# A change to a kernel

A Trainium2 kernel in Tile for eight cores. Each change is traced through the code before it is run; then its result is given, and at the end why.

## The inputs

From the reference program:

~~~python
kernel_name = 'mk_prb_d1_jaxref_r4_c44b06'
~~~

The reference program's inputs, by name, type and shape, before any split over the cores:

~~~text
L0_attn_x: bfloat16 [2, 2048, 256]
L0_attn_W_Q: bfloat16 [16, 64, 256]
L0_attn_b_Q: bfloat16 [16, 64]
L0_attn_W_K: bfloat16 [16, 64, 256]
L0_attn_b_K: bfloat16 [16, 64]
L0_attn_W_V: bfloat16 [16, 64, 256]
L0_attn_b_V: bfloat16 [16, 64]
L0_attn_W_O: bfloat16 [16, 256, 64]
L0_attn_b_O: bfloat16 [256]
L0_ffn_router_weight: bfloat16 [32, 256]
L0_ffn_e_score_correction_bias: bfloat16 [32]
L0_ffn_gate_up_proj: bfloat16 [32, 256, 256]
L0_ffn_down_proj: bfloat16 [32, 256, 128]
L0_ffn_shared_gate: bfloat16 [512, 256]
L0_ffn_shared_up: bfloat16 [512, 256]
L0_ffn_shared_down: bfloat16 [256, 512]
~~~

## The kernel

This version passes the check below.

~~~python
import numpy as np
import ml_dtypes
import concourse.bass as bass
import concourse.tile as tile
from concourse import mybir
from concourse.kernels.custom_comms.mesh import (
    tile_mesh_allgather_device,
    tile_mesh_alltoall_device,
    tile_mesh_reducescatter_device,
)
BF = mybir.dt.bfloat16
F32 = mybir.dt.float32
I32 = mybir.dt.int32
ALU = mybir.AluOpType
ACTF = mybir.ActivationFunctionType
AX = mybir.AxisListType
GROUPS = [list(range(8))]
ROW = 288
ONES2 = float(np.array([0x3F803F80], np.uint32).view(np.float32)[0])
def input_shard_spec():
    heads = ("core_a", "core_b")
    every = ("core_a", "core_b", "hbm")
    return {
        "L0_attn_W_Q": (heads, None, None),
        "L0_attn_W_K": (heads, None, None),
        "L0_attn_W_V": (heads, None, None),
        "L0_attn_b_Q": (heads, None),
        "L0_attn_b_K": (heads, None),
        "L0_ffn_gate_up_proj": (every, None, None),
        "L0_ffn_down_proj": (every, None, None),
    }
def _consts():
    bf = ml_dtypes.bfloat16
    p = np.arange(128)
    ident = np.eye(128)
    same = (p[:, None] // 64) == (p[None, :] // 64)
    tri = (same & (p[:, None] <= p[None, :])).astype(np.float32)
    e = p // 32
    pre = ((e[:, None] == e[None, :]) & (p[:, None] < p[None, :])).astype(np.float32)
    alle = (e[:, None] == e[None, :]).astype(np.float32)
    cbf = np.stack([ident, tri, pre, alle], axis=1).astype(bf)
    j = (p % 32) // 8
    r = p % 8
    base = r * 8 + j * 2
    cf = np.zeros((128, 28), np.float32)
    cf[:, 0] = base
    cf[:, 1] = base + 1
    cf[:, 2] = 4096 + p
    cf[:, 4:20] = (np.arange(16)[None, :] % 4) * 128 + p[:, None]
    for k in range(4):
        cf[:, 20 + k] = e == k
        cf[:, 24 + k] = -1.0 * (e == k)
    return cbf, cf
def kernel(tc: tile.TileContext, ins: dict, outs: list) -> None:
    nc = tc.nc
    out = outs[0]
    x = ins["L0_attn_x"]
    cbf_np, cf_np = _consts()
    cbf_d = nc.inline_tensor(cbf_np, name="cbf_const")
    cf_d = nc.inline_tensor(cf_np, name="cf_const")
    tab_mine = nc.dram_tensor("tab_mine", [512, ROW], BF)
    tab_all = nc.dram_tensor("tab_all", [4096, ROW], BF)
    part_d = nc.dram_tensor("part_d", [4096 + 128, 256], BF)
    rout_d = nc.dram_tensor("rout_d", [512, 256], BF)
    from contextlib import ExitStack
    ctx = ExitStack()
    sb = ctx.enter_context(tc.sbuf_pool(name="sb", bufs=1))
    wk = ctx.enter_context(tc.sbuf_pool(name="wk", bufs=2))
    pp = ctx.enter_context(tc.psum_pool(name="pp", bufs=1))
    ET = mybir.EngineType
    def ps_s():
        return pp.tile([128, 512], F32, name="ps_s", tag="s", bufs=5)
    def ps_r(dt=F32, n=512):
        return pp.tile([128, n], dt, name="ps_r", tag="r", bufs=3)
    ps_st = ps_mi = ps_r
    with ctx, nc.allow_non_contiguous_dma(reason="small loads"), tc.manual_schedule(
        engines={ET.PE, ET.Activation, ET.DVE, ET.Pool, ET.SP}
    ):
        def load_T(eng, name, src, rows, cols):
            t = sb.tile([128, cols // 128, rows], BF, name=name)
            eng.dma_start_transpose(out=t[:], in_=src)
            return t
        pid = nc.sync.partition_id()
        xf = x.rearrange("b t d -> (b t) d")
        xt = []
        for c in range(4):
            t = sb.tile([128, 4, 256], BF, name=f"xt{c}")
            nc.sync.dma_start(
                out=t[:],
                in_=xf[bass.ds(pid % 2 * 2048 + c * 512, 512), :].rearrange("(t p) d -> p t d", p=128),
            )
            xt.append(t)
        wkT = load_T(nc.scalar, "wkT", ins["L0_attn_W_K"].rearrange("h k d -> (h k) d"), 256, 256)
        wqT = load_T(nc.scalar, "wqT", ins["L0_attn_W_Q"].rearrange("h k d -> (h k) d"), 256, 256)
        wvT = load_T(nc.scalar, "wvT", ins["L0_attn_W_V"].rearrange("h k d -> (h k) d"), 256, 256)
        cb = sb.tile([128, 4, 128], BF, name="cb")
        nc.gpsimd.dma_start(out=cb[:], in_=cbf_d[:, :, :])
        ident, tri, pre_m, alle = cb[:, 0, :], cb[:, 1, :], cb[:, 2, :], cb[:, 3, :]
        bqk = sb.tile([128, 4], BF, name="bqk")
        nc.gpsimd.dma_start(out=bqk[:, 2:4], in_=ins["L0_attn_b_K"].rearrange("(a h) k -> (h k) a", a=2))
        nc.gpsimd.dma_start(out=bqk[:, 0:2], in_=ins["L0_attn_b_Q"].rearrange("(a h) k -> (h k) a", a=2))
        pidg = nc.gpsimd.partition_id()
        xo = sb.tile([128, 4, 256], BF, name="xo")
        for b in range(2):
            nc.sync.dma_start(
                out=xo[b * 64:(b + 1) * 64, :, :],
                in_=x[b, :, :].rearrange("(j r p) d -> r p j d", r=8, p=64)[bass.ds(pid, 1), :, :, :].rearrange("r p j d -> (r p) j d"),
            )
        cf = sb.tile([128, 28], F32, name="cf")
        nc.sync.dma_start(out=cf[:], in_=cf_d[:, :])
        eb = sb.tile([128, 32], BF, name="eb")
        nc.sync.dma_start(out=eb[:], in_=ins["L0_ffn_e_score_correction_bias"][:].unsqueeze(0).broadcast_to([128, 32]))
        rwT = load_T(nc.sync, "rwT", ins["L0_ffn_router_weight"][:, :], 32, 256)
        wo_n = sb.tile([128, 2, 16, 64], BF, name="wo_n")
        for dt_ in range(2):
            nc.sync.dma_start(
                out=wo_n[:, dt_, :, :],
                in_=ins["L0_attn_W_O"][:, dt_ * 128:(dt_ + 1) * 128, :].rearrange("h d k -> d h k"),
            )
        sgT = load_T(nc.sync, "sgT", ins["L0_ffn_shared_gate"][:, :], 512, 256)
        suT = load_T(nc.sync, "suT", ins["L0_ffn_shared_up"][:, :], 512, 256)
        sdT = load_T(nc.sync, "sdT", ins["L0_ffn_shared_down"][:, :], 256, 512)
        guT = load_T(nc.sync, "guT", ins["L0_ffn_gate_up_proj"].rearrange("e o h -> (e o) h"), 1024, 256)
        dnT = load_T(nc.sync, "dnT", ins["L0_ffn_down_proj"].rearrange("e h i -> (e h) i"), 1024, 128)
        woT = sb.tile([128, 8, 256], BF, name="woT")
        for dt_ in range(2):
            nc.sync.dma_start_transpose(
                out=woT[:, :, dt_ * 128:(dt_ + 1) * 128],
                in_=wo_n[:, dt_, :, :].rearrange("p h k -> p (h k)"),
            )
        bv = sb.tile([128, 8], BF, name="bv")
        nc.sync.dma_start(out=bv[:], in_=ins["L0_attn_b_V"].rearrange("(a h) k -> (h k) a", a=8))
        bo = sb.tile([128, 256], BF, name="bo")
        nc.sync.dma_start(out=bo[:], in_=ins["L0_attn_b_O"][:].unsqueeze(0).broadcast_to([128, 256]))
        wz = sb.tile([128, 512], BF, name="wz")
        nc.gpsimd.memset(wz[:], 0.0)
        def warm_pe(n, w=512):
            for _ in range(n):
                for k in range(2):
                    ps = ps_s()
                    nc.tensor.matmul(out=ps[:, 0:w], lhsT=wz[:, 0:128], rhs=wz[:, 0:w], start=True, stop=True)
        warm_pe(10)
        QA = [sb.tile([128, 2048], BF, name=f"QA{h}") for h in range(4)]
        KA = [sb.tile([128, 2048], BF, name=f"KA{h}") for h in range(4)]
        V = sb.tile([128, 16, 4, 65], BF, name="V")
        for h in range(4):
            lo = (1 - h % 2) * 64
            nc.vector.memset(QA[h][lo:lo + 64, :].bitcast(F32), 0.0)
            nc.gpsimd.memset(KA[h][lo:lo + 64, :].bitcast(F32), ONES2)
        mcols = [sb.tile([128, 128], BF, name=f"mcol{k}") for k in range(6)]
        for t in mcols:
            nc.gpsimd.memset(t[:], 0.0)
        nc.gpsimd.memset(V[:, :, :, 64:65], 1.0)
        zt = sb.tile([128, 256], BF, name="zt")
        nc.gpsimd.memset(zt[:], 0.0)
        nc.sync.dma_start(
            out=part_d[:, :].rearrange("(n p) c -> p n c", p=128),
            in_=zt[:].unsqueeze(1).broadcast_to([128, 33, 256]),
        )
        iota5 = sb.tile([128, 512], F32, name="iota5")
        nc.gpsimd.iota(iota5[:], [[1, 512]], base=0, channel_multiplier=0, allow_small_or_imprecise_dtypes=True)
        warm = sb.tile([128, 1], F32, name="warm")
        nc.vector.memset(warm[:], 1.0)
        eps = sb.tile([128, 1], F32, name="eps")
        nc.vector.memset(eps[:], 1e-5)
        nc.scalar.activation(out=warm[:], in_=warm[:], func=ACTF.Sqrt)
        bqf = sb.tile([128, 4], F32, name="bqf")
        bq8 = sb.tile([128, 2], F32, name="bq8")
        nc.gpsimd.tensor_copy(out=bqf[:], in_=bqk[:])
        nc.gpsimd.tensor_scalar(out=bq8[:], in0=bqf[:, 0:2], scalar1=0.125, scalar2=None, op0=ALU.mult)
        def ln_stats(src, nm):
            st = wk.tile([128, 4, 6], F32, name=f"st_{nm}", tag="lnst")
            mv = sb.tile([128, 4, 2], F32, name=f"mv_{nm}")
            for i in range(4):
                nc.vector.bn_stats(out=st[:, i, :], in_=src[:, i, :])
            for i in range(4):
                nc.vector.bn_aggr(out=mv[:, i, :], in_=st[:, i, :])
            rs = sb.tile([128, 4], F32, name=f"rs_{nm}")
            nc.scalar.activation(out=rs[:], in_=mv[:, :, 1], func=ACTF.Sqrt, bias=eps[:, 0:1])
            return mv, rs
        xnT = [sb.tile([128, 2, 512], BF, name=f"xnT{c}") for c in range(4)]
        def ln_chunk(c, mv, rs):
            nc.vector.reciprocal(out=rs[:], in_=rs[:])
            xn = wk.tile([128, 4, 256], BF, name="xn")
            for i in (3, 0, 1, 2):
                (nc.gpsimd if i == 3 else nc.vector).tensor_scalar(
                    out=xn[:, i, :], in0=xt[c][:, i, :], scalar1=mv[:, i, 0:1], scalar2=rs[:, i:i + 1],
                    op0=ALU.subtract, op1=ALU.mult,
                )
            pt = ps_st(BF, 1024)
            for dt_ in range(2):
                for i in range(4):
                    nc.tensor.transpose(
                        out=pt[:, dt_ * 512 + i * 128: dt_ * 512 + (i + 1) * 128],
                        in_=xn[:, i, dt_ * 128:(dt_ + 1) * 128], identity=ident,
                    )
            return pt
        def kq_mm(ps, wT, c, pr):
            for dt_ in range(2):
                nc.tensor.matmul(
                    out=ps, lhsT=wT[:, dt_, pr * 128:(pr + 1) * 128], rhs=xnT[c][:, dt_, :],
                    start=dt_ == 0, stop=dt_ == 1,
                )
        def k_evac(ps, c, pr, split=False):
            for par in range(2):
                rows = slice(par * 64, par * 64 + 64)
                if split and par:
                    nc.vector.tensor_scalar(
                        out=KA[2 * pr + par][rows, c * 512:(c + 1) * 512], in0=ps[rows],
                        scalar1=bqf[rows, 2 + pr:3 + pr], scalar2=None, op0=ALU.add,
                    )
                    continue
                nc.scalar.activation(
                    out=KA[2 * pr + par][rows, c * 512:(c + 1) * 512], in_=ps[rows], func=ACTF.Identity,
                    bias=bqf[rows, 2 + pr:3 + pr], scale=1.0,
                )
        def q_evac(ps, c, pr, split=False):
            for par in range(2):
                rows = slice(par * 64, par * 64 + 64)
                if split and par:
                    nc.vector.tensor_scalar(
                        out=QA[2 * pr + par][rows, c * 512:(c + 1) * 512], in0=ps[rows],
                        scalar1=0.125, scalar2=bq8[rows, pr:pr + 1], op0=ALU.mult, op1=ALU.add,
                    )
                    continue
                nc.scalar.activation(
                    out=QA[2 * pr + par][rows, c * 512:(c + 1) * 512], in_=ps[rows], func=ACTF.Identity,
                    bias=bq8[rows, pr:pr + 1], scale=0.125,
                )
        def k_pair(c, pr):
            ps = ps_mi()
            kq_mm(ps[:], wkT, c, pr)
            k_evac(ps[:], c, pr, True)
        def q_pair(c, pr):
            ps = ps_mi()
            kq_mm(ps[:], wqT, c, pr)
            q_evac(ps[:], c, pr, True)
        def v_half(c, hf, ps):
            for k in range(2):
                i = hf * 2 + k
                for dt_ in range(2):
                    nc.tensor.matmul(
                        out=ps[:, k * 256:(k + 1) * 256], lhsT=xnT[c][:, dt_, i * 128:(i + 1) * 128],
                        rhs=wvT[:, dt_, :], start=dt_ == 0, stop=dt_ == 1,
                    )
            nc.scalar.activation(
                out=V[:, c * 4 + hf * 2:c * 4 + hf * 2 + 2, :, 0:64],
                in_=ps.rearrange("p (t h k) -> p t h k", t=2, h=4), func=ACTF.Copy,
            )
        stages = [(c, pr) for c in range(4) for pr in range(2)]
        items = [(s, qt) for s in range(8) for qt in range(4)]
        NI = len(items)
        mxs = {}
        def unit(t, kc):
            s, qt = items[t]
            c, pr = stages[s]
            q0 = c * 512 + qt * 128
            if kc == 0:
                mxs[t] = wk.tile([128, 2, 4], F32, name="mx", bufs=6)
            ps = [ps_s(), ps_s()]
            for k in range(2):
                h = 2 * pr + (1 - k)
                rows = slice((1 - k) * 64, (1 - k) * 64 + 64)
                nc.tensor.matmul(
                    out=ps[k][:], lhsT=QA[h][rows, q0:q0 + 128], rhs=KA[h][rows, kc * 512:(kc + 1) * 512],
                    start=True, stop=True,
                )
            for k in range(2):
                nc.vector.tensor_reduce(out=mxs[t][:, k, kc:kc + 1], in_=ps[k][:], axis=AX.X, op=ALU.max)
        def fin_max(t):
            s, qt = items[t]
            c, pr = stages[s]
            q0 = c * 512 + qt * 128
            mc = mcols[t % 6]
            nc.vector.tensor_reduce(
                out=mc[:].rearrange("p (a b) -> p a b", a=2)[:, :, 0], in_=mxs[t][:], axis=AX.X, op=ALU.max, negate=True)
            if t < 2:
                return
            nc.sync.dma_start(out=QA[2 * pr][64:65, q0:q0 + 128], in_=mc[:, 64:65])
            nc.sync.dma_start(out=QA[2 * pr + 1][0:1, q0:q0 + 128], in_=mc[:, 0:1])
        def fin_pe(t):
            if t >= 2:
                return
            s, qt = items[t]
            c, pr = stages[s]
            q0 = c * 512 + qt * 128
            pt = ps_mi(BF, 128)
            nc.tensor.transpose(out=pt[:], in_=mcols[t % 6][:], identity=ident)
            nc.scalar.activation(out=QA[2 * pr][64:65, q0:q0 + 128], in_=pt[64:65, :], func=ACTF.Copy)
            nc.scalar.activation(out=QA[2 * pr + 1][0:1, q0:q0 + 128], in_=pt[0:1, :], func=ACTF.Copy)
        sts = {}
        avs = {}
        pts = {}
        Ons = {}
        def st_step(g):
            t, k = divmod(g, 8)
            s, qt = items[t]
            c, pr = stages[s]
            h = 2 * pr + k // 4
            q0 = c * 512 + qt * 128
            ps = ps_st()
            for m in range(4):
                kt = (k % 4) * 4 + m
                nc.tensor.matmul(
                    out=ps[:, m * 128:(m + 1) * 128], lhsT=KA[h][:, kt * 128:(kt + 1) * 128],
                    rhs=QA[h][:, q0:q0 + 128], start=True, stop=True,
                )
            pt = wk.tile([128, 512], BF, name="pt", bufs=12)
            nc.scalar.activation(out=pt[:], in_=ps[:], func=ACTF.Exp)
            pts[g] = pt
        def av_burst(j, steps=range(4)):
            t, par = divmod(j, 2)
            s, qt = items[t]
            c, pr = stages[s]
            h = 2 * pr + par
            if steps[0] == 0:
                avs[j] = ps_r(F32, 65)
            av = avs[j]
            for i in steps:
                pt = pts.pop(4 * j + i)
                for m in range(4):
                    kt = i * 4 + m
                    nc.tensor.matmul(
                        out=av[:], lhsT=pt[:, m * 128:(m + 1) * 128], rhs=V[:, kt, h, :],
                        start=kt == 0, stop=kt == 15,
                    )
            if steps[-1] == 3:
                av_fin(t, par, avs.pop(j))
        a2a_src = [sb.tile([128, 8, 64], BF, name=f"a2s{s}") for s in range(8)]
        a2a_dst = [sb.tile([128, 8, 64], BF, name=f"a2d{s}") for s in range(8)]
        avcs = {}
        def av_fin(t, par, av):
            s, qt = items[t]
            if par == 0:
                avcs[t] = wk.tile([128, 2, 65], F32, name="avc")
            avc = avcs[t]
            nc.scalar.activation(out=avc[:, par, :], in_=av[:], func=ACTF.Copy)
            if par == 0:
                return
            rl = wk.tile([128, 2], F32, name="rl")
            nc.vector.reciprocal(out=rl[:], in_=avc[:, :, 64])
            if qt == 0:
                Ons[s] = wk.tile([128, 4, 2, 64], BF, name="On")
            nc.gpsimd.tensor_tensor(
                out=Ons[s][:, qt, :, :], in0=avc[:, :, 0:64],
                in1=rl[:].unsqueeze(2).broadcast_to([128, 2, 64]), op=ALU.mult,
            )
        def a2a(s):
            pt = ps_mi(BF, 512)
            On = Ons.pop(s)
            for qt in range(4):
                nc.tensor.transpose(
                    out=pt[:, qt * 128:(qt + 1) * 128], in_=On[:, qt, :, :].rearrange("p a b -> p (a b)"), identity=ident)
            nc.scalar.activation(out=a2a_src[s][:].rearrange("p r t -> p (r t)"), in_=pt[:], func=ACTF.Copy)
            tile_mesh_alltoall_device(tc, a2a_dst[s][:], a2a_src[s][:], replica_groups=GROUPS)
        sh = {}
        xnf = wk.tile([128, 4, 256], F32, name="xnf", tag="ev")
        tab = sb.tile([128, 4, ROW], BF, name="tab")
        xlo = sb.tile([128, 4, 256], BF, name="xlo")
        xoT = sb.tile([128, 2, 512], BF, name="xoT")
        xlT = sb.tile([128, 2, 512], BF, name="xlT")
        mr = sb.tile([128, 8, 16], BF, name="mr")
        pre = sb.tile([128, 4, 256], F32, name="pre")
        def own_ln():
            mv, rs = stat
            nc.vector.reciprocal(out=rs[:], in_=rs[:])
            for i in range(4):
                nc.gpsimd.tensor_scalar(
                    out=xnf[:, i, :], in0=xo[:, i, :], scalar1=mv[:, i, 0:1], scalar2=rs[:, i:i + 1],
                    op0=ALU.subtract, op1=ALU.mult,
                )
            nc.gpsimd.tensor_copy(out=tab[:, :, 0:256], in_=xnf[:])
            nc.gpsimd.tensor_tensor(out=xlo[:], in0=xnf[:], in1=tab[:, :, 0:256], op=ALU.subtract)
        def own_T(src, dst):
            pt = ps_mi(BF, 1024)
            for dt_ in range(2):
                for i in range(4):
                    nc.tensor.transpose(
                        out=pt[:, dt_ * 512 + i * 128: dt_ * 512 + (i + 1) * 128],
                        in_=src[:, i, dt_ * 128:(dt_ + 1) * 128], identity=ident,
                    )
            nc.scalar.activation(out=dst[:, 0, :], in_=pt[:, 0:512], func=ACTF.Copy)
            nc.vector.tensor_copy(out=dst[:, 1, :], in_=pt[:, 512:1024])
        def router():
            plg = ps_mi(F32, 128)
            for i in range(4):
                n = 0
                for src in (xoT, xlT):
                    for dt_ in range(2):
                        nc.tensor.matmul(
                            out=plg[:, i * 32:(i + 1) * 32], lhsT=src[:, dt_, i * 128:(i + 1) * 128],
                            rhs=rwT[:, dt_, :], start=n == 0, stop=n == 3,
                        )
                        n += 1
            sc = sb.tile([128, 4, 32], F32, name="sc")
            nc.scalar.activation(out=sc[:].rearrange("p a b -> p (a b)"), in_=plg[:], func=ACTF.Tanh, scale=0.5)
            nc.gpsimd.tensor_scalar(out=sc[:], in0=sc[:], scalar1=0.5, scalar2=0.5, op0=ALU.mult, op1=ALU.add)
            scb = sb.tile([128, 4, 32], F32, name="scb")
            nc.gpsimd.tensor_tensor(out=scb[:], in0=sc[:], in1=eb[:].unsqueeze(1).broadcast_to([128, 4, 32]), op=ALU.add)
            mx8 = sb.tile([128, 4, 8], F32, name="mx8")
            for i in range(4):
                nc.vector.max(out=mx8[:, i, :], in_=scb[:, i, :])
            msk = sb.tile([128, 4, 32], F32, name="msk")
            for i in range(4):
                nc.gpsimd.tensor_scalar(out=msk[:, i, :], in0=scb[:, i, :], scalar1=mx8[:, i, 7:8], scalar2=None, op0=ALU.is_ge)
            mk = sb.tile([128, 8, 4, 4], BF, name="mk")
            nc.gpsimd.tensor_copy(out=mk[:], in_=msk[:].rearrange("p j (s e) -> p s j e", s=8))
            wt = sb.tile([128, 4, 32], F32, name="wt")
            nc.gpsimd.tensor_tensor(out=wt[:], in0=sc[:], in1=msk[:], op=ALU.mult)
            sh["wt"] = wt
            tile_mesh_alltoall_device(tc, mr[:], mk[:].rearrange("p s j e -> p s (j e)"), replica_groups=GROUPS)
        def router2():
            wt = sh.pop("wt")
            wsum = sb.tile([128, 4], F32, name="wsum")
            nc.vector.tensor_reduce(out=wsum[:], in_=wt[:], axis=AX.X, op=ALU.add)
            nc.vector.tensor_scalar(out=wsum[:], in0=wsum[:], scalar1=1e-20, scalar2=0.4, op0=ALU.add, op1=ALU.mult)
            nc.vector.reciprocal(out=wsum[:], in_=wsum[:])
            nc.gpsimd.tensor_tensor(out=tab[:, :, 256:288], in0=wt[:], in1=wsum[:].unsqueeze(2).broadcast_to([128, 4, 32]), op=ALU.mult)
            nc.gpsimd.dma_start(out=tab_mine[:, :].rearrange("(j p) f -> p j f", p=128), in_=tab[:])
            tile_mesh_allgather_device(tc, tab_all[:, :], tab_mine[:, :], replica_groups=GROUPS)
        hs = sb.tile([128, 4, 512], BF, name="hs")
        xb = sb.tile([128, 4, 256], F32, name="xb")
        def sh_bias():
            bvb = sb.tile([128, 8, 128], BF, name="bvb")
            nc.gpsimd.tensor_copy(out=bvb[:], in_=bv[:].unsqueeze(2).broadcast_to([128, 8, 128]))
            sh["bvb"] = bvb
        def sh_bias2():
            bias_o = sb.tile([128, 256], F32, name="bias_o")
            bvb = sh.pop("bvb")
            ps = ps_mi(F32, 256)
            for k in range(8):
                nc.tensor.matmul(out=ps[:], lhsT=bvb[:, k, :], rhs=woT[:, k, :], start=k == 0, stop=k == 7)
            nc.vector.tensor_tensor(out=bias_o[:], in0=ps[:], in1=bo[:], op=ALU.add)
            nc.gpsimd.tensor_tensor(out=xb[:], in0=xo[:], in1=bias_o[:].unsqueeze(1).broadcast_to([128, 4, 256]), op=ALU.add)
        def sh_gate(si):
            pg = ps_mi()
            for dt_ in range(2):
                nc.tensor.matmul(out=pg[:], lhsT=sgT[:, dt_, si * 128:(si + 1) * 128], rhs=xoT[:, dt_, :], start=dt_ == 0, stop=dt_ == 1)
            th = wk.tile([128, 512], BF, name="th2")
            nc.scalar.activation(out=th[:], in_=pg[:], func=ACTF.Tanh, scale=0.5)
            a = wk.tile([128, 512], BF, name="sa", tag="eg2")
            nc.vector.tensor_scalar(out=a[:], in0=pg[:], scalar1=0.5, scalar2=None, op0=ALU.mult)
            nc.gpsimd.tensor_tensor(out=th[:], in0=th[:], in1=a[:], op=ALU.mult)
            nc.gpsimd.tensor_tensor(out=a[:], in0=th[:], in1=a[:], op=ALU.add)
            sh[si] = a
        def sh_up(si):
            pu = ps_mi()
            for dt_ in range(2):
                nc.tensor.matmul(out=pu[:], lhsT=suT[:, dt_, si * 128:(si + 1) * 128], rhs=xoT[:, dt_, :], start=dt_ == 0, stop=dt_ == 1)
            u = wk.tile([128, 512], BF, name="eu")
            nc.scalar.activation(out=u[:], in_=pu[:], func=ACTF.Copy)
            nc.gpsimd.tensor_tensor(out=hs[:, si, :], in0=sh.pop(si)[:], in1=u[:], op=ALU.mult)
        def sh_down(i2):
            py = ps_mi()
            for k in range(2):
                i = i2 * 2 + k
                for si in range(4):
                    nc.tensor.matmul(out=py[:, k * 256:(k + 1) * 256], lhsT=hs[:, si, i * 128:(i + 1) * 128], rhs=sdT[:, si, :], start=si == 0, stop=si == 3)
            nc.vector.tensor_tensor(
                out=pre[:, i2 * 2:i2 * 2 + 2, :].rearrange("p a b -> p (a b)"), in0=py[:],
                in1=xb[:, i2 * 2:i2 * 2 + 2, :].rearrange("p a b -> p (a b)"), op=ALU.add)
        idx_g = sb.tile([128, 16], I32, name="idx_g")
        idx_s = sb.tile([128, 16], I32, name="idx_s")
        ext = sb.tile([128, 2, 68], BF, name="ext")
        cnt = sb.tile([128, 2], BF, name="cnt")
        lsb = sb.tile([128, 128], BF, name="lsb")
        ge = sb.tile([128, 2, 2, 512], BF, name="ge")
        exm = sb.tile([128, 2, 4, 2, 68], BF, name="exm")
        r16 = sb.tile([128, 16, 68], F32, name="r16")
        def pos1():
            mperm = sb.tile([128, 4, 4, 8], BF, name="mperm")
            nc.vector.tensor_copy(out=mperm[:], in_=mr[:].rearrange("p r (j e) -> p e j r", e=4))
            pl = ps_mi(F32, 128)
            nc.tensor.matmul(out=pl[:], lhsT=tri, rhs=mperm[:].rearrange("p e j r -> p (e j r)"), start=True, stop=True)
            nc.vector.tensor_copy(out=lsb[:], in_=pl[:])
        def pos2():
            plt = ps_mi(BF, 128)
            nc.tensor.transpose(out=plt[:], in_=lsb[:], identity=ident)
            nc.vector.tensor_copy(out=ext[:, :, 0:64], in_=plt[:].rearrange("p (b t) -> p b t", b=2))
            nc.vector.tensor_copy(out=cnt[:], in_=ext[:, :, 63])
        def pos3():
            pT = ps_mi(F32, 4)
            nc.tensor.matmul(out=pT[:, 0:2], lhsT=pre_m, rhs=cnt[:], start=True, stop=True)
            nc.tensor.matmul(out=pT[:, 2:3], lhsT=alle, rhs=cnt[:, 0:1], start=True, stop=True)
            ts = sb.tile([128, 4], F32, name="ts")
            nc.vector.tensor_copy(out=ts[:, 0:3], in_=pT[:, 0:3])
            nc.vector.tensor_tensor(out=ts[:, 1:2], in0=ts[:, 1:2], in1=ts[:, 2:3], op=ALU.add)
            te = sb.tile([128, 2], F32, name="te")
            nc.vector.tensor_tensor(out=te[:], in0=ts[:, 0:2], in1=cnt[:], op=ALU.add)
            tse = sb.tile([128, 2, 2], F32, name="tse")
            nc.vector.tensor_scalar(out=tse[:, 0, :], in0=ts[:, 0:2], scalar1=512.0, scalar2=None, op0=ALU.min)
            nc.vector.tensor_scalar(out=tse[:, 1, :], in0=te[:], scalar1=512.0, scalar2=None, op0=ALU.min)
            nc.vector.tensor_copy(out=ext[:, :, 64], in_=tse[:, 0, :])
            nc.vector.tensor_tensor(out=ext[:, :, 65], in0=tse[:, 0, :], in1=ext[:, :, 64], op=ALU.subtract)
            nc.vector.tensor_copy(out=ext[:, :, 66], in_=cf[:, 0:2])
            nc.vector.memset(ext[:, :, 67:68], 1.0)
            for a in range(2):
                for b in range(2):
                    nc.gpsimd.tensor_scalar(out=ge[:, a, b, :], in0=iota5[:], scalar1=tse[:, a, b:b + 1], scalar2=None, op0=ALU.is_ge)
        def pos4():
            for a in range(2):
                nc.gpsimd.tensor_tensor(
                    out=exm[:, a, :, :, :].rearrange("p e b f -> p e (b f)"),
                    in0=ext[:].rearrange("p b f -> p (b f)").unsqueeze(1).broadcast_to([128, 4, 136]),
                    in1=cf[:, 20 + 4 * a:24 + 4 * a].unsqueeze(2).broadcast_to([128, 4, 136]), op=ALU.mult)
        def pos5(e):
            pr = ps_mi(F32, 272)
            for k in range(4):
                n = 0
                for a in range(2):
                    for b in range(2):
                        nc.tensor.matmul(
                            out=pr[:, k * 68:(k + 1) * 68], lhsT=ge[:, a, b, k * 128:(k + 1) * 128], rhs=exm[:, a, e, b, :],
                            start=n == 0, stop=n == 3,
                        )
                        n += 1
            nc.scalar.activation(out=r16[:, e * 4:(e + 1) * 4, :].rearrange("p a b -> p (a b)"), in_=pr[:], func=ACTF.Copy)
        def pos6():
            cl = sb.tile([128, 16], F32, name="cl")
            nc.vector.tensor_tensor(out=cl[:], in0=cf[:, 4:20], in1=r16[:, :, 64], op=ALU.subtract)
            nc.vector.tensor_tensor(out=cl[:], in0=cl[:], in1=r16[:, :, 65], op=ALU.subtract)
            cmp = sb.tile([128, 16, 64], BF, name="cmp")
            nc.vector.tensor_tensor(out=cmp[:], in0=r16[:, :, 0:64], in1=cl[:].unsqueeze(2).broadcast_to([128, 16, 64]), op=ALU.is_le)
            tok = sb.tile([128, 16], F32, name="tok")
            nc.vector.tensor_reduce(out=tok[:], in_=cmp[:], axis=AX.X, op=ALU.add)
            nc.vector.scalar_tensor_tensor(out=tok[:], in0=r16[:, :, 66], scalar=64.0, in1=tok[:], op0=ALU.mult, op1=ALU.add)
            nc.vector.tensor_tensor(out=tok[:], in0=tok[:], in1=r16[:, :, 67], op=ALU.mult)
            nc.vector.tensor_copy(out=idx_g[:], in_=tok[:])
            inv = sb.tile([128, 16], F32, name="inv")
            nc.vector.tensor_scalar(out=inv[:], in0=r16[:, :, 67], scalar1=-1.0, scalar2=1.0, op0=ALU.mult, op1=ALU.add)
            nc.vector.scalar_tensor_tensor(out=tok[:], in0=inv[:], scalar=cf[:, 2:3], in1=tok[:], op0=ALU.mult, op1=ALU.add)
            nc.vector.tensor_copy(out=idx_s[:], in_=tok[:])
        xes, wss, egs, eus = {}, {}, {}, {}
        def ex_gather(e):
            xe = wk.tile([128, 4, ROW], BF, name="xe")
            for k in range(4):
                ct = e * 4 + k
                nc.gpsimd.indirect_dma_start(
                    out=xe[:, k, :], out_offset=None, in_=tab_all[:, :],
                    in_offset=bass.IndirectOffsetOnAxis(ap=idx_g[:, ct:ct + 1].bitcast(mybir.dt.uint32), axis=0),
                )
            xes[e] = xe
        def ex_T(e):
            xe = xes[e]
            ws = wk.tile([128, 4], F32, name="ws")
            nc.gpsimd.tensor_scalar(
                out=ws[:].unsqueeze(2), in0=xe[:, :, bass.ds(256 + pidg * 4 + e, 1)], scalar1=0.5, scalar2=None, op0=ALU.mult,
            )
            wss[e] = ws
            xeT = wk.tile([128, 2, 512], BF, name="xeT")
            pt = ps_mi(BF, 1024)
            for dt_ in range(2):
                for k in range(4):
                    nc.tensor.transpose(
                        out=pt[:, dt_ * 512 + k * 128: dt_ * 512 + (k + 1) * 128],
                        in_=xe[:, k, dt_ * 128:(dt_ + 1) * 128], identity=ident,
                    )
            nc.scalar.activation(out=xeT[:, 0, :], in_=pt[:, 0:512], func=ACTF.Copy)
            nc.vector.tensor_copy(out=xeT[:, 1, :], in_=pt[:, 512:1024])
            xes[e] = xeT
        def ex_gate(e):
            xeT = xes[e]
            pg = ps_mi()
            for dt_ in range(2):
                nc.tensor.matmul(out=pg[:], lhsT=guT[:, dt_, e * 256:e * 256 + 128], rhs=xeT[:, dt_, :], start=dt_ == 0, stop=dt_ == 1)
            g = wk.tile([128, 512], BF, name="eg2")
            nc.vector.tensor_scalar(out=g[:], in0=pg[:], scalar1=7.0, scalar2=None, op0=ALU.min)
            th = wk.tile([128, 512], BF, name="th2")
            nc.scalar.activation(out=th[:], in_=g[:], func=ACTF.Tanh, scale=0.5)
            egs[e] = (g, th)
        def ex_up(e):
            xeT = xes.pop(e)
            pu = ps_mi()
            for dt_ in range(2):
                nc.tensor.matmul(out=pu[:], lhsT=guT[:, dt_, e * 256 + 128:e * 256 + 256], rhs=xeT[:, dt_, :], start=dt_ == 0, stop=dt_ == 1)
            u = wk.tile([128, 512], BF, name="eu")
            nc.vector.tensor_scalar(out=u[:], in0=pu[:], scalar1=7.0, scalar2=-7.0, op0=ALU.min, op1=ALU.max)
            g, th = egs.pop(e)
            nc.vector.scalar_tensor_tensor(out=g[:], in0=th[:], scalar=1.0, in1=g[:], op0=ALU.add, op1=ALU.mult)
            hh = wk.tile([128, 512], BF, name="hh")
            nc.gpsimd.tensor_tensor(out=hh[:], in0=u[:], in1=g[:], op=ALU.mult)
            eus[e] = hh
        def ex_down(e, k2):
            hh = eus[e]
            py = ps_mi()
            for k in range(2):
                kk = k2 * 2 + k
                nc.tensor.matmul(out=py[:, k * 256:(k + 1) * 256], lhsT=hh[:, kk * 128:(kk + 1) * 128], rhs=dnT[:, 0, e * 256:(e + 1) * 256], start=True, stop=True)
            for k in range(2):
                kk = k2 * 2 + k
                yw = wk.tile([128, 256], BF, name="yw", bufs=6)
                if k:
                    nc.vector.tensor_scalar(
                        out=yw[:], in0=py[:, k * 256:(k + 1) * 256], scalar1=wss[e][:, kk:kk + 1], scalar2=None, op0=ALU.mult)
                else:
                    nc.scalar.activation(out=yw[:], in_=py[:, k * 256:(k + 1) * 256], func=ACTF.Copy, scale=wss[e][:, kk:kk + 1])
                ct = e * 4 + kk
                nc.gpsimd.indirect_dma_start(
                    out=part_d[:, :], out_offset=bass.IndirectOffsetOnAxis(ap=idx_s[:, ct:ct + 1].bitcast(mybir.dt.uint32), axis=0),
                    in_=yw[:], in_offset=None, compute_op=ALU.add,
                )
        rt = sb.tile([128, 4, 256], BF, name="rt")
        def routed_rs():
            tile_mesh_reducescatter_device(
                tc, rout_d[:, :], part_d[0:4096, :], "R (S n) c -> S n c", replica_groups=GROUPS,
            )
        def routed_load():
            nc.sync.dma_start(out=rt[:], in_=rout_d[:, :].rearrange("(j p) c -> p j c", p=128))
        def routed_add():
            nc.gpsimd.tensor_tensor(out=pre[:], in0=pre[:], in1=rt[:], op=ALU.add)
        def out_part(s):
            c, pr = stages[s]
            ps = ps_mi(F32, 256)
            for n in range(4):
                nc.tensor.matmul(
                    out=ps[:], lhsT=a2a_dst[s][:, 2 * n:2 * n + 2, :].rearrange("p b t -> p (b t)"),
                    rhs=woT[:, n * 2 + pr, :], start=n == 0, stop=n == 3,
                )
            if pr == 0:
                nc.vector.tensor_tensor(out=pre[:, c, :], in0=ps[:], in1=pre[:, c, :], op=ALU.add)
                return
            fin = wk.tile([128, 256], BF, name="fin")
            nc.vector.tensor_tensor(out=fin[:], in0=ps[:], in1=pre[:, c, :], op=ALU.add)
            ev = wk.tile([128, 8, 256], BF, name="ev")
            tile_mesh_allgather_device(tc, ev[:], fin[:], "R p f -> S p R f", replica_groups=GROUPS)
            for b in range(2):
                (nc.sync if b else nc.scalar if c == 3 else nc.sync).dma_start(
                    out=out[b, c * 512:(c + 1) * 512, :].rearrange("(r p) d -> p r d", p=64),
                    in_=ev[b * 64:(b + 1) * 64, :, :],
                )
        bg = {"a": [], "d": [], "n": []}
        def at(kind, j, f, *args):
            bg[kind].append((j, len(bg[kind]), lambda: f(*args)))
        for c, hf in ((2, 1), (3, 0), (3, 1)):
            at("a", 0, lambda c=c, hf=hf: v_half(c, hf, ps_r()[:]))
        at("a", 2, q_pair, 0, 1)
        at("d", 2, k_pair, 0, 1)
        at("a", 3, k_pair, 1, 1)
        at("d", 3, k_pair, 2, 1)
        at("d", 4, k_pair, 3, 1)
        at("n", 2, own_ln)
        at("a", 5, own_T, tab, xoT)
        at("a", 6, own_T, xlo, xlT)
        at("a", 7, router)
        at("n", 8, router2)
        at("a", 8, q_pair, 1, 0)
        at("a", 9, q_pair, 1, 1)
        at("n", 9, sh_bias)
        at("d", 11, pos1)
        at("d", 13, pos2)
        at("d", 15, pos3)
        at("n", 16, pos4)
        for e in range(4):
            at("a", 19 + e, pos5, e)
        at("n", 24, pos6)
        at("n", 24, ex_gather, 0)
        at("n", 25, ex_gather, 1)
        at("a", 10, q_pair, 2, 0)
        at("a", 12, q_pair, 2, 1)
        for si in range(4):
            at("a", (13, 15, 17, 23)[si], sh_gate, si)
            at("a", (14, 16, 18, 24)[si], sh_up, si)
        at("d", 21, sh_bias2)
        at("a", 25, sh_down, 0)
        at("a", 26, sh_down, 1)
        at("d", 27, q_pair, 3, 0)
        at("d", 28, q_pair, 3, 1)
        for e in range(4):
            j0 = 29 + 5 * e
            at("d", j0, ex_T, e)
            at("d", j0 + 1, ex_gate, e)
            if e + 2 < 4:
                at("n", j0 + 1, ex_gather, e + 2)
            at("d", j0 + 2, ex_up, e)
            at("a", j0 + 5, ex_down, e, 0)
            at("a", j0 + 6, ex_down, e, 1)
        for s in range(7):
            at("a", 8 * (s + 1) + 3, a2a, s)
        at("d", 49, out_part, 0)
        at("d", 51, out_part, 2)
        at("d", 53, out_part, 4)
        at("n", 52, routed_rs)
        at("n", 57, routed_load)
        at("n", 59, routed_add)
        at("a", 60, out_part, 1)
        at("a", 61, out_part, 3)
        at("a", 62, out_part, 5)
        at("d", 63, out_part, 6)
        for k in bg:
            bg[k].sort()
        units = [(t, kc) for t in range(NI) for kc in range(4)]
        un = 0
        def emit_units(n):
            nonlocal un
            while un < min(n, len(units)):
                unit(*units[un])
                t_ = units[un][0]
                un += 1
                if sum(1 for u in units[:un] if u[0] == t_) == 4:
                    fin_max(t_)
        def xT_copy(c, pt):
            nc.vector.tensor_copy(out=xnT[c][:].rearrange("p a t -> p (a t)"), in_=pt[:])
        def kq(which, c, pr):
            ps = ps_r()
            kq_mm(ps[:], wkT if which == "k" else wqT, c, pr)
            (k_evac if which == "k" else q_evac)(ps[:], c, pr)
        st0 = ln_stats(xt[0], "c0")
        st1 = ln_stats(xt[1], "c1")
        T0 = ln_chunk(0, *st0)
        warm_pe(2)
        st2 = ln_stats(xt[2], "c2")
        xT_copy(0, T0)
        kq("k", 0, 0)
        kq("q", 0, 0)
        T1 = ln_chunk(1, *st1)
        st3 = ln_stats(xt[3], "c3")
        xT_copy(1, T1)
        kq("k", 1, 0)
        T2 = ln_chunk(2, *st2)
        v_half(0, 0, ps_r()[:])
        xT_copy(2, T2)
        kq("k", 2, 0)
        T3 = ln_chunk(3, *st3)
        emit_units(1)
        xT_copy(3, T3)
        kq("k", 3, 0)
        emit_units(2)
        stat = ln_stats(xo, "o")
        nc.scalar.activation(out=warm[:], in_=warm[:], func=ACTF.Exp)
        v_half(0, 1, ps_r()[:])
        emit_units(3)
        v_half(1, 0, ps_r()[:])
        emit_units(4)
        v_half(1, 1, ps_r()[:])
        emit_units(5)
        v_half(2, 0, ps_r()[:])
        emit_units(6)
        fin_pe(0)
        def slot(kind, j):
            q = bg[kind]
            if q and q[0][0] <= j:
                q.pop(0)[2]()
                while q and (j < 5 or j > 59 or kind == "n") and q[0][0] <= j:
                    q.pop(0)[2]()
        def st2(g):
            for q in (g, g + 1):
                if q < NI * 8:
                    st_step(q)
        NJ = NI * 2
        jd = 0
        for j in range(NJ):
            t, half = divmod(j, 2)
            last = j == NJ - 1
            st2(4 * j)
            if half == (1 if t < 2 else 0) and t + 1 < NI:
                fin_pe(t + 1)
            slot("d", j)
            emit_units(10 + 2 * (j + 1) if j > 4 else 8 + 2 * (j + 1))
            st2(4 * j + 2)
            slot("n", j)
            slot("a", j)
            while jd < j - (2 if j < 2 else 0):
                av_burst(jd)
                jd += 1
        av_burst(NJ - 1)
        assert un == len(units), un
        for k in bg:
            while bg[k]:
                bg[k].pop(0)[2]()
        a2a(7)
        out_part(7)
~~~

## The check

Each version is built for the chip and then run in the instruction-level simulator with its race detector on. The run must end, and the outputs must be finite and agree with the reference within bounds. A version can fail by a data race, a semaphore race, a deadlock, NaN or inf, wrong values, a read of memory that it has not written, or a refusal by the build. The simulator fills memory that was never written with NaN and refuses most reads of bytes that still belong to an earlier tile. Tile gives a tile its slot at its first write; tiles of one tag take their slots in the order in which the code first writes them, while other ready work may be reordered; a deadlock over slots is found when the kernel is built. The race detector takes semaphore waits and drains, with what follows from them, as order. Queue order serves between TensorE's matmuls and transposes, except in the row-tile case below; on another engine it does not order a compute instruction's write after an earlier compute instruction's read, whatever the distance. It also counts as data races, when nothing orders them, two engines on one PSUM bank and 32-partition quadrant, reads included; two matmuls from different row tiles of one tiling mode into one bank and quadrant; and two Pool instructions in which different Q7 cores both read or both write the same 16 partitions, the cores being counted from each operand's start partition. A wait on an engine's compute instruction covers its earlier compute instructions. Most reads of SBUF or PSUM bytes last written under another tensor's name are refused, padding included.

## Change 1, to the kernel above

~~~diff
--- before.py
+++ after.py
@@ -274,12 +274,12 @@
             mc = mcols[t % 6]
             nc.vector.tensor_reduce(
                 out=mc[:].rearrange("p (a b) -> p a b", a=2)[:, :, 0], in_=mxs[t][:], axis=AX.X, op=ALU.max, negate=True)
-            if t < 2:
+            if t < 2 or t > 29:
                 return
             nc.sync.dma_start(out=QA[2 * pr][64:65, q0:q0 + 128], in_=mc[:, 64:65])
             nc.sync.dma_start(out=QA[2 * pr + 1][0:1, q0:q0 + 128], in_=mc[:, 0:1])
         def fin_pe(t):
-            if t >= 2:
+            if 2 <= t <= 29:
                 return
             s, qt = items[t]
             c, pr = stages[s]
@@ -515,21 +515,23 @@
                         )
                         n += 1
             nc.scalar.activation(out=r16[:, e * 4:(e + 1) * 4, :].rearrange("p a b -> p (a b)"), in_=pr[:], func=ACTF.Copy)
-        def pos6():
-            cl = sb.tile([128, 16], F32, name="cl")
-            nc.vector.tensor_tensor(out=cl[:], in0=cf[:, 4:20], in1=r16[:, :, 64], op=ALU.subtract)
-            nc.vector.tensor_tensor(out=cl[:], in0=cl[:], in1=r16[:, :, 65], op=ALU.subtract)
-            cmp = sb.tile([128, 16, 64], BF, name="cmp")
-            nc.vector.tensor_tensor(out=cmp[:], in0=r16[:, :, 0:64], in1=cl[:].unsqueeze(2).broadcast_to([128, 16, 64]), op=ALU.is_le)
-            tok = sb.tile([128, 16], F32, name="tok")
-            nc.vector.tensor_reduce(out=tok[:], in_=cmp[:], axis=AX.X, op=ALU.add)
-            nc.vector.scalar_tensor_tensor(out=tok[:], in0=r16[:, :, 66], scalar=64.0, in1=tok[:], op0=ALU.mult, op1=ALU.add)
-            nc.vector.tensor_tensor(out=tok[:], in0=tok[:], in1=r16[:, :, 67], op=ALU.mult)
-            nc.vector.tensor_copy(out=idx_g[:], in_=tok[:])
-            inv = sb.tile([128, 16], F32, name="inv")
-            nc.vector.tensor_scalar(out=inv[:], in0=r16[:, :, 67], scalar1=-1.0, scalar2=1.0, op0=ALU.mult, op1=ALU.add)
-            nc.vector.scalar_tensor_tensor(out=tok[:], in0=inv[:], scalar=cf[:, 2:3], in1=tok[:], op0=ALU.mult, op1=ALU.add)
-            nc.vector.tensor_copy(out=idx_s[:], in_=tok[:])
+        cl = sb.tile([128, 16], F32, name="cl")
+        cmp = sb.tile([128, 16, 64], BF, name="cmp")
+        tok = sb.tile([128, 16], F32, name="tok")
+        inv = sb.tile([128, 16], F32, name="inv")
+        def pos6(hf):
+            z = slice(hf * 8, hf * 8 + 8)
+            nc.vector.tensor_tensor(out=cl[:, z], in0=cf[:, 4 + hf * 8:12 + hf * 8], in1=r16[:, z, 64], op=ALU.subtract)
+            nc.vector.tensor_tensor(out=cl[:, z], in0=cl[:, z], in1=r16[:, z, 65], op=ALU.subtract)
+            nc.vector.tensor_tensor(out=cmp[:, z], in0=r16[:, z, 0:64], in1=cl[:, z].unsqueeze(2).broadcast_to([128, 8, 64]), op=ALU.is_le)
+            nc.vector.tensor_reduce(out=tok[:, z], in_=cmp[:, z], axis=AX.X, op=ALU.add)
+            nc.vector.scalar_tensor_tensor(out=tok[:, z], in0=r16[:, z, 66], scalar=64.0, in1=tok[:, z], op0=ALU.mult, op1=ALU.add)
+            nc.vector.tensor_tensor(out=tok[:, z], in0=tok[:, z], in1=r16[:, z, 67], op=ALU.mult)
+            nc.vector.tensor_copy(out=idx_g[:, z], in_=tok[:, z])
+            nc.gpsimd.tensor_scalar(out=inv[:, z], in0=r16[:, z, 67], scalar1=-1.0, scalar2=1.0, op0=ALU.mult, op1=ALU.add)
+            nc.gpsimd.tensor_scalar(out=inv[:, z], in0=inv[:, z], scalar1=cf[:, 2:3], scalar2=None, op0=ALU.mult)
+            nc.gpsimd.tensor_tensor(out=inv[:, z], in0=inv[:, z], in1=tok[:, z], op=ALU.add)
+            nc.gpsimd.tensor_copy(out=idx_s[:, z], in_=inv[:, z])
         xes, wss, egs, eus = {}, {}, {}, {}
         def ex_gather(e):
             xe = wk.tile([128, 4, ROW], BF, name="xe")
@@ -651,35 +653,36 @@
         at("d", 15, pos3)
         at("n", 16, pos4)
         for e in range(4):
-            at("a", 19 + e, pos5, e)
-        at("n", 24, pos6)
-        at("n", 24, ex_gather, 0)
+            at("d", (18, 19, 20, 21)[e], pos5, e)
+        at("n", 21, pos6, 0)
+        at("n", 22, ex_gather, 0)
+        at("n", 23, pos6, 1)
         at("n", 25, ex_gather, 1)
         at("a", 10, q_pair, 2, 0)
-        at("a", 12, q_pair, 2, 1)
+        at("a", 13, q_pair, 2, 1)
         for si in range(4):
-            at("a", (13, 15, 17, 23)[si], sh_gate, si)
-            at("a", (14, 16, 18, 24)[si], sh_up, si)
-        at("d", 21, sh_bias2)
-        at("a", 25, sh_down, 0)
-        at("a", 26, sh_down, 1)
-        at("d", 27, q_pair, 3, 0)
-        at("d", 28, q_pair, 3, 1)
+            at("a", (12, 14, 16, 23)[si], sh_gate, si)
+            at("a", (14, 15, 17, 24)[si], sh_up, si)
+        at("d", 22, sh_bias2)
+        at("d", 25, q_pair, 3, 0)
+        at("d", 26, q_pair, 3, 1)
+        at("a", 30, sh_down, 0)
+        at("a", 31, sh_down, 1)
         for e in range(4):
-            j0 = 29 + 5 * e
+            j0 = 28 + 5 * e
             at("d", j0, ex_T, e)
             at("d", j0 + 1, ex_gate, e)
             if e + 2 < 4:
                 at("n", j0 + 1, ex_gather, e + 2)
             at("d", j0 + 2, ex_up, e)
-            at("a", j0 + 5, ex_down, e, 0)
-            at("a", j0 + 6, ex_down, e, 1)
+            at("a", j0 + 4, ex_down, e, 0)
+            at("a", j0 + 5, ex_down, e, 1)
         for s in range(7):
             at("a", 8 * (s + 1) + 3, a2a, s)
-        at("d", 49, out_part, 0)
-        at("d", 51, out_part, 2)
-        at("d", 53, out_part, 4)
-        at("n", 52, routed_rs)
+        at("d", 48, out_part, 0)
+        at("d", 50, out_part, 2)
+        at("d", 52, out_part, 4)
+        at("n", 50, routed_rs)
         at("n", 57, routed_load)
         at("n", 59, routed_add)
         at("a", 60, out_part, 1)
~~~

### Trace

1. The diff, hunk by hunk.
 - `fin_max`: t = 30, 31 now return before the two SP DMAs. `fin_pe`: t = 30, 31 now transpose `mcols[t % 6]` into a tag "r" PSUM tile and copy two rows into `QA` on ScalarE.
 - `pos6`: split into halves `z` = 0:8 and 8:16. `cl`, `cmp`, `tok`, `inv` are made once outside. The four ops that form `idx_s` move to Pool and go through `inv`.
 - Schedule: `pos5` goes to list "d" at 18–21; `pos6` at "n" 21 and 23; gathers at 22 and 25; `sh_*` and `q_pair` shift; the expert blocks start at 28; `ex_down` sits at j0+4 and j0+5; `out_part` 0/2/4 go to 48/50/52; `routed_rs` goes to 50.

2. Is `fin_pe(30)` traced after `fin_max(30)` and before its consumer? Units traced by the end of step j > 4 number 10 + 2(j+1). Unit 123, the last of t = 30, needs 124, reached at j = 56. `fin_pe(t + 1)` runs at half 0 for t ≥ 2, so `fin_pe(30)` is at j = 58 and `fin_pe(31)` at j = 60. `fin_max(31)` needs 128 units, reached at j = 58. The readers are `st_step(240)` at j = 60 for t = 30 and `st_step(248)` at j = 62 for t = 31. Each row is thus written at least two steps ahead of its first read. For t = 29 the DMA branch remains (`t > 29` is false) and `2 <= 29 <= 29` returns in `fin_pe`, so every t has exactly one writer.

3. Are the rows right? `mc` viewed as (2, 64) takes the negated maxima in columns 0 and 64; k = 0 is the odd head, so column 0 belongs to `QA[2*pr+1]` row 0 and column 64 to `QA[2*pr]` row 64. The transpose puts these at partitions 0 and 64, and the copies read `pt[0:1]` and `pt[64:65]` into those rows. Other columns of `mcols` are memset to 0, so nothing unwritten is read. Buffers 0 and 1 were last used by t = 24 and 25; the write after the DMA read is a dependency on one tile that Tile tracks. The bf16 transpose writes 128 elements from the start of a tile, an even dense run, which the Trainium skill's page on PSUM gives as landing at its own addresses.

4. Can the two extra tag "r" tiles wedge the three slots? At j = 58 the earlier holders are `av` tiles, finished inside one `av_burst` and released by a ScalarE copy, and `st_step` and helper tiles whose evacuations are traced beside their matmuls. `fin_pe` needs only `fin_max`, already on the DVE queue. Its ScalarE copies wait for the PE transpose alone. No earlier instruction waits for a later one.

5. `pos6(0)` inputs. It reads `r16[:, 0:8]`, written by `pos5(0)` and `pos5(1)`. List "d" after j = 4 holds 11, 13, 15, 18, 19, 20, 21, 22, 25, 26, 28..., one pop a step and none collide, so `pos5` runs at 18–21 on time. `exm` comes from `pos4` at "n" 16, after `pos3` at "d" 15. `pos6(0)` at "n" 21 follows all four. `pos6(1)` at 23 reads 8:16, written at 20 and 21. Slices: `cf[:, 4:12]` and `cf[:, 12:20]` cover columns 4–19; `cl[:, z].unsqueeze(2)` is [128, 8, 1], broadcast to [128, 8, 64], matching `cmp[:, z]`.

6. Do the Pool lines compute the same `idx_s`? Formerly inv·(4096+p) + tok, with tok already multiplied by the valid flag. Now inv = 1 − valid, then times `cf[:, 2:3]`, then plus `tok`: the same sum, of integers below 2^24, exact in fp32. `tok` is no longer overwritten, and `idx_g` is copied from it earlier. All operands are SBUF, and Pool already runs `tensor_scalar` with mult, `tensor_tensor` with add and `tensor_copy` in this kernel. A pointer scalar on Pool already serves `ln_chunk`. The rounding in the fp32 to int32 copy cannot matter on integer values.

7. Pool hazards. The Pool ops form a chain through `inv` over 128 partitions from partition 0, so each core reads and writes its own 16. `tok` comes from DVE and the wait is Tile's. Bytes of `r16`, `idx_g` and `idx_s` touched by the two halves are disjoint columns. Second-half writes at 23 beside gather 0 still in flight touch other bytes of `idx_g`.

8. Gathers: `ex_gather(0)` reads `idx_g` 0:4 and `ex_gather(1)` 4:8, both after `pos6(0)`. Gathers 2 and 3 fall at "n" 29 and 34, after `pos6(1)`. With two `xe` buffers, gather 2 needs `ex_T(0)`, traced at "d" 28; gather 3 needs `ex_T(1)` at 33. `tab_all` is issued at "n" 8.

9. List "a": 10 `q_pair`, 11 `a2a(0)`, 12 gate 0, 13 `q_pair(2,1)`, 14 up 0, then gate 1 (listed at 14) at 15, up 1 at 16, gate 2 at 17, up 2 at 18, `a2a(1)` at 19. Each gate precedes its up and at most one `sa` is open. Gate 3 and up 3 are at 23 and 24. `sh_down` at 30 and 31 reads `hs` complete at 24 and `xb` from `sh_bias2` at 22, whose `bvb` is made at "n" 9. `ex_gate(0)`, sharing eg2 and th2, starts at 29.

10. Query projections: `q_pair(2,1)` at 13 serves unit 80, first reached at j = 35; `q_pair(3,0)` at 25 serves unit 96 at j = 43; `q_pair(3,1)` at 26 serves later ones.

11. Experts: `ex_up(e)` at j0+2 precedes `ex_down` at j0+4. For e = 2, j = 43 has `ex_down(2,1)` first and `a2a(4)` slips to 44. For e = 3, the downs are at 47 and 48. `routed_rs` at "n" 50 is therefore traced after the last scatter, and its read of `part_d` depends on all sixteen. Does `ws` or `hh` run out? The buffer of e is next written at j0+10 or later, after the downs.

12. Collective order: `routed_rs` now precedes `a2a(5)` at 51. Every core traces the same order, and the reduce-scatter needs nothing from `a2a(5)`. `out_part(4)` at 52 follows `a2a(4)` at 44. The sums into `pre`: `sh_down` 30/31, `out_part` 0/2/4 at 48–52, `routed_add` at 59, `out_part(6)` at 63; odd parts read `pre` from 60, all dependencies on one tile. The internals of the mesh helpers are not printed.

13. Weighing: no ordering, slot, index or legality fault was found. The riskiest new access is `fin_pe(30)` reading `mcols[0]` and filling `QA` row 64; `fin_max(30)` at j = 56 and `st_step(240)` at j = 60 bracket it. Next is the scatter index through `inv`, which step 6 closes. The forecast is that the version passes.

Verdict before the run: it passes the check (chance of passing: 90 in 100).

### Result

The version passed the check.

## Why change 1 passed

A near version read memory that it had not written, or went out of bounds:

~~~text
concourse.bass_interp.WorkerFailure: Worker process crashed during simulation: 1 (exit code 1), 2 (exit code 1), 3 (exit code 1), 4 (exit code 1), 5 (exit code 1), 6 (exit code 1), 7 (exit code 1), 8 (exit code 1)
Worker 1 raised RuntimeError: Attempt to read data for sbuf tensor r16_279 (id: 86) accessed memory that's partially uninitialized
(The other workers' errors are in this exception's `raised`, and on stderr.)
~~~

From that version to this one:

~~~diff
--- before.py
+++ after.py
@@ -654,5 +654,5 @@
         at("n", 16, pos4)
         for e in range(4):
-            at("a", 18 + e, pos5, e)
+            at("d", (18, 19, 20, 21)[e], pos5, e)
         at("n", 21, pos6, 0)
         at("n", 22, ex_gather, 0)
@@ -664,5 +664,5 @@
             at("a", (12, 14, 16, 23)[si], sh_gate, si)
             at("a", (14, 15, 17, 24)[si], sh_up, si)
-        at("d", 20, sh_bias2)
+        at("d", 22, sh_bias2)
         at("d", 25, q_pair, 3, 0)
         at("d", 26, q_pair, 3, 1)
~~~

The easiest place to break was `pos6(1)`, which reads `r16[:, z, ...]` for columns 8:16. Columns 12:16 come only from `pos5(3)`. Inside a step the loop calls `slot("d", j)`, then `slot("n", j)`, then `slot("a", j)`, and from j = 5 to j = 59 lists "d" and "a" pop at most one entry a step, while list "n" pops all that is due.

In the near version `at("a", 18 + e, pos5, e)` joined a crowded list. With `up 0` ahead of `gate 1` at 14, `up 2` pops at 18, `pos5(0)` at 19, `pos5(1)` at 20, `a2a(1)` at 21, `pos5(2)` at 22 and `pos5(3)` at 23. List "n" runs `pos6(1)` at 23 before that "a" slot, so it read columns 12:16 before any write. That fits the message that `r16_279` is "partially uninitialized"; the message does not name the reader, likely the first `tensor_tensor` of `pos6(1)`.

The passing line `at("d", (18, 19, 20, 21)[e], pos5, e)` has nothing else due in "d" at 18 to 21, so all four pieces are traced before `pos6(0)` at 21 and `pos6(1)` at 23. The rule comes from the code's trace order: a read traced ahead of its write gets no wait on it.

On a chip. No chip run of this version is shown, and a pass in the simulator leaves that open.

The trace in hindsight. The forecast was right. Step 5 decided it: it popped `pos5` at 18 to 21 and set `pos6(1)` at 23 after them, which is the order that the near version lost. Step 1 miscounts one detail: three DVE ops formed `idx_s` before, and four Pool ops replace them. The recount agrees: 124 units at j = 56, 128 at 58, unit 80 at j = 35, unit 96 at 43, `a2a(4)` at 44. Step 13 ranked `fin_pe(30)` as riskiest; its bracket of 56, 58 and 60 is correct, while the near run shows `r16` to be the tighter spot. The result settles the slot doubt of step 4 and the unprinted mesh helpers of step 12 for this run on the simulator.

To carry over. When work is moved between lists that pop one entry a step, replay the pops, ties and backlog included, with the order of the lists inside a step. Check that every piece of a tile is traced as written before the first read that covers it.
